# Reordering of PE transposes, DVE reciprocals and DVE low-part subtractions around the unit and half boundaries of both attention layers

A Trainium2 kernel in raw Bass, reviewed for correctness before it was run.

## The reference

~~~python
import numpy as np
import jax
import jax.numpy as jnp
def _softmax(x, axis=-1):
    return jax.nn.softmax(x, axis=axis)
def _gelu(x):
    return jax.nn.gelu(x, approximate=True)
def _silu(x):
    return jax.nn.silu(x)
def _sigmoid(x):
    return jax.nn.sigmoid(x)
def _layernorm(x, axis=-1, eps=1e-5):
    m = jnp.mean(x, axis=axis, keepdims=True)
    v = jnp.var(x, axis=axis, keepdims=True)
    return (x - m) / jnp.sqrt(v + eps)
def _scatter_add(tgt, idx, src, axis=0):
    return tgt.at[idx].add(src)
def _segment_sum(src, seg, n):
    return jax.ops.segment_sum(src, seg, n)
kernel_name = 'mk_conv_seq_d2_conv_nchw512_367a32'
def setup_inputs(seed: int = 0):
    np.random.seed(seed)
    _w = jnp.asarray
    def _rec_inputs():
        import jax
        import jax.numpy as jnp
        _gk = jax.random.key(seed)
        x = -0.0002928 + 1 * jax.random.normal(jax.random.fold_in(_gk, 1), (8, 512, 32, 32), jnp.float32)
        return x
    x = _rec_inputs()
    def _L0_conv_setup():
        import jax, jax.numpy as jnp
        import numpy as np
        NHEAD = 8
        GROUPS = 32
        EPS = 1e-05
        def group_norm(x, scale, bias):
            b, c, h, w = x.shape
            xg = x.reshape(b, GROUPS, c // GROUPS, h, w)
            mu = xg.mean(axis=(2, 3, 4), keepdims=True)
            var = xg.var(axis=(2, 3, 4), keepdims=True)
            xg = (xg - mu) * jax.lax.rsqrt(var + EPS)
            return xg.reshape(b, c, h, w) * scale[None, :, None, None] + bias[None, :, None, None]
        key = jax.random.key(seed)
        ks = jax.random.split(key, 3)
        B, C, H, W = (8, 512, 32, 32)
        s = 0.02
        return {'x': jax.random.normal(ks[0], (B, C, H, W), jnp.float32), 'gn1_scale': jnp.ones((C,), jnp.float32), 'gn1_bias': jnp.zeros((C,), jnp.float32), 'w_qkv': jax.random.normal(ks[1], (3 * C, C), jnp.float32) * s, 'b_qkv': jnp.zeros((3 * C,), jnp.float32), 'w_proj': jax.random.normal(ks[2], (C, C), jnp.float32) * s, 'b_proj': jnp.zeros((C,), jnp.float32), 'gn2_scale': jnp.ones((C,), jnp.float32), 'gn2_bias': jnp.zeros((C,), jnp.float32)}
    _L0_conv_all = _L0_conv_setup()
    _L0_conv_in = {k: v for k, v in _L0_conv_all.items() if k in ('gn1_scale', 'gn1_bias', 'w_qkv', 'b_qkv', 'w_proj', 'b_proj', 'gn2_scale', 'gn2_bias', )}
    del _L0_conv_all
    def _L1_conv_setup():
        import jax, jax.numpy as jnp
        import numpy as np
        def _weight_norm(v, g):
            return g[:, None] * v / jnp.linalg.norm(v, axis=1, keepdims=True)
        key = jax.random.key(seed)
        k0, k1, k2 = jax.random.split(key, 3)
        B, C, H, W = (4, 512, 64, 64)
        x = jax.random.normal(k0, (B, C, H, W), dtype=jnp.float32)
        v_qkv = jax.random.normal(k1, (3 * C, C), dtype=jnp.float32) * 0.02
        g_qkv = jnp.ones((3 * C,), dtype=jnp.float32)
        v_out = jax.random.normal(k2, (C, C), dtype=jnp.float32) * 0.02
        g_out = jnp.ones((C,), dtype=jnp.float32)
        return {'x': x, 'v_qkv': v_qkv, 'g_qkv': g_qkv, 'v_out': v_out, 'g_out': g_out}
    _L1_conv_all = _L1_conv_setup()
    _L1_conv_in = {k: v for k, v in _L1_conv_all.items() if k in ('v_qkv', 'g_qkv', 'v_out', 'g_out', )}
    del _L1_conv_all
    return {
        "x": x,
        "L0_conv_gn1_scale": _L0_conv_in["gn1_scale"],
        "L0_conv_gn1_bias": _L0_conv_in["gn1_bias"],
        "L0_conv_w_qkv": _L0_conv_in["w_qkv"],
        "L0_conv_b_qkv": _L0_conv_in["b_qkv"],
        "L0_conv_w_proj": _L0_conv_in["w_proj"],
        "L0_conv_b_proj": _L0_conv_in["b_proj"],
        "L0_conv_gn2_scale": _L0_conv_in["gn2_scale"],
        "L0_conv_gn2_bias": _L0_conv_in["gn2_bias"],
        "L1_conv_v_qkv": _L1_conv_in["v_qkv"],
        "L1_conv_g_qkv": _L1_conv_in["g_qkv"],
        "L1_conv_v_out": _L1_conv_in["v_out"],
        "L1_conv_g_out": _L1_conv_in["g_out"],
    }
def reference(x, L0_conv_gn1_scale, L0_conv_gn1_bias, L0_conv_w_qkv, L0_conv_b_qkv, L0_conv_w_proj, L0_conv_b_proj, L0_conv_gn2_scale, L0_conv_gn2_bias, L1_conv_v_qkv, L1_conv_g_qkv, L1_conv_v_out, L1_conv_g_out):
    import jax
    import jax.numpy as jnp
    def _L0_conv_ref(x, gn1_scale, gn1_bias, w_qkv, b_qkv, w_proj, b_proj, gn2_scale, gn2_bias):
        import jax, jax.numpy as jnp
        import numpy as np
        NHEAD = 8
        GROUPS = 32
        EPS = 1e-05
        def group_norm(x, scale, bias):
            b, c, h, w = x.shape
            xg = x.reshape(b, GROUPS, c // GROUPS, h, w)
            mu = xg.mean(axis=(2, 3, 4), keepdims=True)
            var = xg.var(axis=(2, 3, 4), keepdims=True)
            xg = (xg - mu) * jax.lax.rsqrt(var + EPS)
            return xg.reshape(b, c, h, w) * scale[None, :, None, None] + bias[None, :, None, None]
        b, c, h, w = x.shape
        n = h * w
        ch = c // NHEAD
        hn = group_norm(x, gn1_scale, gn1_bias)
        qkv = jnp.einsum('bchw,oc->bohw', hn, w_qkv) + b_qkv[None, :, None, None]
        qkv = qkv.reshape(b * NHEAD, 3 * ch, n)
        q, k, v = jnp.split(qkv, 3, axis=1)
        scale = ch ** (-0.25)
        wgt = jnp.einsum('bct,bcs->bts', q * scale, k * scale)
        wgt = jax.nn.softmax(wgt, axis=-1)
        a = jnp.einsum('bts,bcs->bct', wgt, v).reshape(b, c, h, w)
        out = jnp.einsum('bchw,oc->bohw', a, w_proj) + b_proj[None, :, None, None]
        out = group_norm(out, gn2_scale, gn2_bias)
        return x + out
    def _L1_conv_ref(x, v_qkv, g_qkv, v_out, g_out):
        import jax, jax.numpy as jnp
        import numpy as np
        def _weight_norm(v, g):
            return g[:, None] * v / jnp.linalg.norm(v, axis=1, keepdims=True)
        B, C, H, W = x.shape
        w_qkv = _weight_norm(v_qkv, g_qkv)
        w_out = _weight_norm(v_out, g_out)
        xt = x.reshape(B, C, H * W)
        qkv = jnp.einsum('oc,bcn->bon', w_qkv, xt)
        rms = jnp.sqrt(jnp.mean(jnp.square(qkv), axis=1, keepdims=True)) + 0.0001
        qkv = qkv / rms
        q, k, v = jnp.split(qkv, 3, axis=1)
        scores = jnp.einsum('bci,bcj->bij', q, k) * C ** (-0.5)
        attn = jax.nn.softmax(scores, axis=-1)
        h = jnp.einsum('bij,bcj->bci', attn, v)
        h = jnp.einsum('oc,bcn->bon', w_out, h).reshape(B, C, H, W)
        return (x + h) * 2.0 ** (-0.5)
    def _gn(v, G=32, eps=1e-5):
        B_, C_, H_, W_ = v.shape
        g = v.reshape(B_, G, C_ // G, H_, W_)
        m = jnp.mean(g, axis=(2, 3, 4), keepdims=True)
        s = jnp.var(g, axis=(2, 3, 4), keepdims=True)
        return ((g - m) / jnp.sqrt(s + eps)).reshape(v.shape)
    def _ln_c(v, eps=1e-6):
        m = jnp.mean(v, axis=1, keepdims=True)
        s = jnp.var(v, axis=1, keepdims=True)
        return (v - m) / jnp.sqrt(s + eps)
    def _ln_t(v, eps=1e-5):
        m = jnp.mean(v, axis=-1, keepdims=True)
        s = jnp.var(v, axis=-1, keepdims=True)
        return (v - m) / jnp.sqrt(s + eps)
    def _to_tokens(v):
        B_, C_, H_, W_ = v.shape
        return v.reshape(B_, C_, H_ * W_).transpose(0, 2, 1)
    def _from_tokens(t, like):
        B_, C_, H_, W_ = like.shape
        return t.transpose(0, 2, 1).reshape(B_, C_, H_, W_)
    x = _L0_conv_ref(x, L0_conv_gn1_scale, L0_conv_gn1_bias, L0_conv_w_qkv, L0_conv_b_qkv, L0_conv_w_proj, L0_conv_b_proj, L0_conv_gn2_scale, L0_conv_gn2_bias)
    x = _L1_conv_ref(x, L1_conv_v_qkv, L1_conv_g_qkv, L1_conv_v_out, L1_conv_g_out)
    return x
_drawn_inputs = setup_inputs
def setup_inputs(seed=0):
    import zlib
    import numpy as np
    out = dict(_drawn_inputs(seed))
    spreads = {'L0_conv_gn1_scale': (1.0, 0.6),
     'L0_conv_gn1_bias': (0.0, 0.1),
     'L0_conv_b_qkv': (0.0, 0.1),
     'L0_conv_b_proj': (0.0, 0.1),
     'L0_conv_gn2_scale': (1.0, 0.2),
     'L0_conv_gn2_bias': (0.0, 0.1),
     'L1_conv_g_qkv': (1.0, 0.2),
     'L1_conv_g_out': (1.0, 0.2)}
    factors = {}
    for name, (base, spread) in spreads.items():
        noise = np.random.default_rng([zlib.crc32(name.encode()), seed]).standard_normal(out[name].shape)
        drawn = base * np.exp(spread * noise) if base else spread * noise
        out[name] = jnp.asarray(drawn.astype(out[name].dtype))
    for name, factor in factors.items():
        out[name] = (out[name] * factor).astype(out[name].dtype)
    return out
~~~

## The kernel before

This version passed the check below.

Parts that the change does not touch are left out, as marked.

~~~python
import concourse.bass as bass
from concourse import mybir
from contextlib import ExitStack
B, C, N = 8, 512, 1024
HEADS = 8
CH = C // HEADS
P = 128
KB = C // P
NT = N // P
HALF = 512
PAIRS = HEADS // 2
UNITS0 = HEADS * 2
UNITS = UNITS0 + 2
STEPS0 = 4 * UNITS0
GN_EPS = 1e-5
RMS_EPS = 1e-4
RES = 2.0 ** -0.5
f32 = mybir.dt.float32
f32r = mybir.dt.float32r
ACT = mybir.ActivationFunctionType
ALU = mybir.AluOpType
AX = mybir.AxisListType
QK_STEPS = (5, 7, 9, 11)
def qk_part(step):
    if step % 16 in QK_STEPS and step < STEPS0 - 16:
        return 4 * (step // 16 + 1) + QK_STEPS.index(step % 16)
    return None
def a_parts(step):
    return [divmod(i, 2) for i, at in enumerate(A_STEPS) if at == step]
def last_values(step):
    return {0: NT - 2, 3: NT - 1}.get(step)
A_STEPS = (47, 49, 51, 53, 57, 60)
BIG = [("qk", j) for j in range(4)] + [("v", i) for i in range(3)]
for _step in range(STEPS0):
    if qk_part(_step) is not None:
        BIG.append(("qk", qk_part(_step)))
    BIG.append(("s", _step))
BIG += [("proj", k) for k in range(KB)] + [("gna", 0), ("gnb", 0)] + [("g", k) for k in range(KB)]
BIG += [("y", 0), ("y", 1), ("y", 2), ("y", 3), ("u", 0), ("u", 1), ("u", 2), ("r", 0)]
BIG += [("u", s) for s in range(3, NT)] + [("s1", t) for t in range(5)]
BIG += [("gna", 1), ("s1", 5), ("gnb", 1), ("s1", 6), ("s1", 7)]
NBIG = len(BIG)
assert NBIG % 2 == 0
HI = [key for key in BIG if key[0] in ("v", "qk", "y", "u")]
BIG_LAST = [key for key in BIG if key not in (("gna", 1), ("gnb", 1))]
SETUP_BIG = 3 * KB
BIG_BASE = SETUP_BIG
DVE_LINKS = 16
SCALE0 = float(CH) ** -0.5
SCALE1 = float(C) ** -0.5
XC_PARTS = [(0, slice(0, HALF)), (0, slice(HALF, N))] + [(k, slice(0, N)) for k in range(1, KB)]
LAG = 5
CREDIT = 1
def build(nc, x, wv_t, wp_t, wqk_t, v_qkv, v_out, wo_t, vecs, consts, out):
    ctx = ExitStack()
    with ctx:
        def sb(name, shape, dt=f32):
            return ctx.enter_context(nc.sbuf_tensor(name, shape, dt))
        def ps(name, cols):
            return ctx.enter_context(nc.psum_tensor(name, [P, cols], f32))
        def sem(name):
            return ctx.enter_context(nc.semaphore(name))
        d_wv = nc.dram_tensor("d_wv", [P, 4096], f32)
        d_wp = nc.dram_tensor("d_wp", [P, 4096], f32)
        d_qk = nc.dram_tensor("d_qk", [PAIRS, P, 2048], f32)
        d_g = nc.dram_tensor("d_g", [P, 4096], f32)
        d_m = nc.dram_tensor("d_m", [P, 4096], f32)
        d_u = nc.dram_tensor("d_u", [P, 4096], f32)
        X = sb("X", [P, KB, N])
        XA = sb("XA", [P, KB, N])
        HH = sb("HH", [P, KB, N], f32r)
        HL = sb("HL", [P, KB, N], f32r)
        VT = sb("VT", [P, NT, N], f32r)
        ST = sb("ST", [P, 10, N], f32r)
        PB = sb("PB", [P, 8, N])
        PT = sb("PT", [P, 4, 2, HALF], f32r)
        W = [sb("W0", [P, 4096], f32r), sb("W1", [P, 4096], f32r)]
        RB = sb("RB", [P, N])
# ... lines 79 to 100 left out
        def pt_slot(u, s):
            if u < UNITS0:
                return PT[:, s % 4, :, :]
            if s < 4:
# ... lines 105 to 227 left out
        def _(sp):
# ... lines 229 to 279 left out
            def body(b, last):
# ... lines 281 to 302 left out
                sp.dma_start(W[1][:].bitcast(f32), d_m[:]).then_inc(s_ld_m, 16)
                if not last:
                    sp.wait_ge(s_xc_ready, (b + 1) * len(XC_PARTS))
                    sp.wait_ge(s_xc_hi, (b + 1) * len(XC_PARTS))
# ... lines 307 to 310 left out
                sp.dma_start(W[0][:].bitcast(f32), d_u[:]).then_inc(s_ld_u, 16)
                if not last:
                    sp.wait_ge(s_big_full, big_count(b, ("y", KB - 1)))
                    own_wait(sp)
                    sp.dma_start(w_qk(0).rearrange("p h k n -> p (h k n)").bitcast(f32), d_qk[0])\
                      .then_inc(ld_qk[0], 16)
                    sp.wait_ge(s_big_full, big_count(b, ("u", NT - 1)))
                    own_wait(sp)
                    sp.dma_start(W[0][:].bitcast(f32), d_wv[:]).then_inc(s_ld_wv, 16)
# ... lines 320 to 328 left out
        def _(pe):
# ... lines 330 to 337 left out
            def group_means(n, tile, bias, done):
                pe.wait_ge(s_gn_mean, n)
                last = mm(tile[:, 0:KB], gavg[:], mv[:, :, 0], start=True, stop=bias is None)
                if bias is not None:
                    last = mm(tile[:, 0:KB], gavg[:], bias, start=False, stop=True)
                last.then_inc(done, 1)
# ... lines 344 to 377 left out
            def body(b, last_batch):
# ... lines 379 to 396 left out
                def project_last_v(s):
                    if s == NT - 2:
                        pe.wait_ge(s_y_out, b * 8 + CREDIT)
                    split_product(ops[s % 2][:], lambda h, k: (HH, HL)[h][:, k, P * s:P * s + P],
# ... lines 401 to 419 left out
                def values0(n):
# ... lines 421 to 427 left out
                    for part in range(2):
                        last = mm(ops[u % 2][:], VT[:, s, P * (u // 2):P * (u // 2) + P], pt_slot(u, s)[:, part, :],
                                  start=(s == 0 and part == 0), stop=(s == 7 and part == 1))
                    if s == 7:
                        last.then_inc(s_o_full, 1)
                def scores0(u, tb):
                    head = u // 2 % 2
                    if tb == 0 and u % 2 == 0:
                        pe.wait_ge((s_stack_a, s_stack_b)[head], (b * PAIRS + u // 4 + 1) * 96)
                    t = released(("s", 4 * u + tb))
# ... lines 438 to 447 left out
                for i in range(3):
                    project_v(i)
                for step in range(STEPS0 + LAG):
                    u, tb, n = step // 4, step % 4, 2 * (step - LAG)
                    if qk_part(step) is not None:
                        project_qk(qk_part(step))
                    if step < STEPS0:
                        scores0(u, tb)
                    if last_values(step):
# ... lines 457 to 460 left out
                    if n > 0:
                        values0(n - 2)
                        values0(n - 1)
                values0(8 * UNITS0 - 2)
                values0(8 * UNITS0 - 1)
                pe.wait_ge(s_ld_wp, b * 16 + 16)
                pe.wait_ge(s_a_hi, b * 8 + 6)
                pe.wait_ge(s_a_lo, b * 6 + 6)
                def project_out(t, o, pairs):
                    for half in range(2):
                        if o == 0 and pairs == [PAIRS - 1]:
                            pe.wait_ge(s_a_hi, b * 8 + 7 + half)
                            pe.wait_ge(s_a_lo_last, b * 2 + 1 + half)
                        cols = slice(HALF * half, HALF * half + HALF)
                        for k in pairs:
                            for i, (wp, ap) in enumerate(((0, 0), (0, 1), (1, 0))):
                                last = mm(t[:, cols], w_full[1][:, wp, k, P * o:P * o + P], (HH, HL)[ap][:, k, cols],
                                          start=(k == 0 and i == 0), stop=(k == PAIRS - 1 and i == 2))
                        if half == 0 and pairs[-1] == PAIRS - 1:
                            last.then_inc(s_proj_half, 1)
                    return last
# ... lines 482 to 490 left out
                def from_x1(kind, k, slot, blocks=range(KB)):
                    t = released((kind, k))
                    for half in range(2):
                        if kind == "g" and (k or half):
                            pe.wait_ge(s_xc_lo, b * len(XC_PARTS) + k + 2)
                        elif kind == "g":
# ... lines 497 to 501 left out
                def project_vp(s):
                    t = released(("u", s))
                    split_product(t[:, 0:HALF], lambda h, k: (HH, HL)[h][:, k, P * s:P * s + P],
                                  lambda h, k: w_full[0][:, h, k, :], range(KB)).then_inc(s_big_full, 1)
                pe.wait_ge(s_ld_g, b * 16 + 16)
                for k in range(KB):
                    from_x1("g", k, 0, range(k + 1))
                pe.wait_ge(s_ld_m, b * 16 + 16)
                from_x1("y", 0, 1)
                from_x1("y", 1, 1)
                t = ops[0]
                pe.wait_ge(s_a_done, b * 16 + 16)
                pe.wait_ge(s_prod_sum, b + 1)
                for s in range(NT):
                    last = mm(t[:, s:s + 1], PB[:, 4, P * s:P * s + P], ones[:, 0:1], start=True, stop=True)
                last.then_inc(s_sum_full, 1)
                from_x1("y", 2, 1)
                from_x1("y", 3, 1)
                pe.wait_ge(s_ld_u, b * 16 + 16)
                for s in range(3):
                    project_vp(s)
                t = released(("r", 0))
                pe.wait_ge(s_diag_ready, b + 1)
                for half in range(2):
                    cols = slice(HALF * half, HALF * half + HALF)
                    last = mm(t[:, cols], ones[:], PB[:, 0, cols], start=True, stop=True)
                last.then_inc(s_big_full, 1)
                for s in range(3, NT):
                    project_vp(s)
                def scores1(i):
                    t = released(("s1", i))
                    for half in range(2):
                        cols = slice(HALF * half, HALF * half + HALF)
                        last = split_product(t[:, cols], lambda h, k: ST[:, 4 * h + k, P * i:P * i + P],
                                             lambda h, k: (HH, HL)[h][:, k, cols], range(KB))
                    last.then_inc(s_big_full, 1)
                def values1(c, e, s):
                    use = 4 * c + e
                    if s == 0:
                        if use >= 2:
                            pe.wait_ge(s_y_out, b * 8 + use - 1 + CREDIT)
                    if e < 2:
                        pe.wait_ge(s_pt_ready, b * 144 + 8 * (UNITS0 + c) + s + 1)
                    ptb = pt_slot(UNITS0 + c, s)
                    for i, (vp, pp) in enumerate(((0, 0), (0, 1), (1, 0))):
                        col = HALF * vp + P * e
                        last = mm(ops[use % 2][:], VT[:, s, col:col + P], ptb[:, pp, :],
                                  start=(s == 0 and i == 0), stop=(s == 7 and i == 2))
                    if s == 7:
                        last.then_inc(s_o_full, 1)
                pe.wait_ge(s_y_ready, b * 4 + 4)
                for i in range(4):
                    scores1(i)
                pe.wait_ge(s_vp_ready, b * 8 + 8)
                for c in range(2):
                    for tb in range(4):
                        if c == 0:
                            scores1(4 + tb)
                            if tb == 0 and not last_batch:
                                group_means(2 * b + 3, released(("gna", 1)), None, s_big_full)
                            if tb == 1 and not last_batch:
                                group_vars(2 * b + 3, released(("gnb", 1)), s_big_full)
                        transposes(UNITS0 + c, 2 * tb)
                        transposes(UNITS0 + c, 2 * tb + 1)
                        if tb:
                            for s in (2 * tb - 2, 2 * tb - 1):
                                values1(c, 0, s)
                                values1(c, 1, s)
                    for s in (6, 7):
                        values1(c, 0, s)
                        values1(c, 1, s)
                    for e in (2, 3):
                        for s in range(8):
                            values1(c, e, s)
            each_batch(pe, body)
        @block.scalar
        def _(act):
            act_fn = nc.scalar.activation
            def square_sums(n, src, col):
                if n > 1:
                    act.wait_ge(s_square_sum, n - 1)
                act_fn(RB[:, 0:HALF], src, ACT.Square, accum_out=ssq[:, col:col + 1]).then_inc(s_square_sum, 1)
            def product_hi(i):
                act.wait_ge(s_big_full, i + 1)
                if i == 2 * KB:
                    act.wait_ge(s_const_set, 1)
                for cols, factor in product_parts(i):
                    at = HALF * (i % KB)
                    last = act_fn(product_stage(i // KB)[:, at + cols.start:at + cols.stop], big[i % 2][:, cols],
                                  ACT.Copy, scale=factor)
                last.then_inc(s_prod_hi, 1)
            act.wait_ge(s_in_l1v, 4 * 16)
            for j in range(4):
                square_sums(j + 1, w1_block(8 + j), 8 + j)
            act.wait_ge(s_in_l1, 8 * 16)
            for j in range(8):
                square_sums(j + 5, w1_block(j), j)
                if j == 4:
                    product_hi(0)
            product_hi(1)
            act.wait_ge(s_in_vout, 16)
            for j in range(4):
                square_sums(j + 13, XA[:, j // 2, HALF * (j % 2):HALF * (j % 2 + 1)], 12 + j)
            product_hi(2)
            product_hi(3)
            act.wait_ge(s_in_l0, 32)
            for w, src in ((W[0], X[:, 0:2, :]), (W[1], X[:, 2:4, :])):
                act_fn(w[:, 0:2048], src.rearrange("p a n -> p (a n)"), ACT.Copy).then_inc(s_split_hi, 1)
            act.wait_ge(s_in_qk, 16 * PAIRS)
            for i in range(PAIRS):
                if i % 2 == 0:
                    product_hi(KB + i // 2)
                for part, factor in ((0, SCALE0), (1, 1.0)):
                    last = act_fn(qk_part_of(VT[:, 2 * i, :], part), qk_part_of(wqk_stage(i), part),
                                  ACT.Copy, scale=factor)
                last.then_inc(s_split_hi, 1)
            product_hi(KB + 2)
            product_hi(KB + 3)
            product_hi(2 * KB)
            product_hi(2 * KB + 1)
            def norm_hi(n):
                for k in range(KB):
                    act.wait_ge(s_hn_f, n * 4 + k + 1)
                    act_fn(HH[:, k, :], XA[:, k, :], ACT.Copy).then_inc(s_hn_hi, 1)
            norm_hi(0)
            product_hi(2 * KB + 2)
            product_hi(2 * KB + 3)
            def body(b, last_batch):
                def full(key):
                    act.wait_ge(s_big_full, big_count(b, key))
                    return big[big_at(b, key) % 2]
                def v_hi(i):
                    t = full(("v", i))
                    act_fn(v_heads(2 * i, 2 * i + 2)[:, :, 0:4:3, :], t[:, :].rearrange("p (q x d) -> p q x d", x=2, d=CH), ACT.Copy)\
                        .then_inc(s_big_hi, 1)
                def last_v_hi(s):
# ... lines 638 to 676 left out
                for i in range(3):
                    v_hi(i)
                for step in range(STEPS0 + LAG):
                    u, tb, n = step // 4, step % 4, 2 * (step - LAG)
                    if qk_part(step) is not None:
                        qk_hi(qk_part(step))
                    if n >= 0:
                        pt_hi(n // 8, n % 8)
                        pt_hi(n // 8, n % 8 + 1)
                    if tb == 2 and u >= 2:
                        corr(u - 2, 0)
                    if tb == 0 and u >= 3:
                        corr(u - 3, 1)
                    if step < STEPS0:
                        exps(u, tb)
                    if last_values(step):
# ... lines 693 to 695 left out
                a_hi(3, 0)
                corr(UNITS0 - 1, 0)
                corr(UNITS0 - 1, 1)
                a_hi(3, 1)
                for o in range(KB):
# ... lines 701 to 718 left out
                act.wait_ge(s_diag_ready, b + 1)
                for s in range(NT):
                    t = full(("u", s))
                    act_fn(VT[:, s, 0:HALF], t[:, 0:HALF], ACT.Copy, scale=rcol[:, s:s + 1])\
# ... lines 723 to 729 left out
                for c in range(2):
                    for tb in range(4):
                        pt_hi(UNITS0 + c, 2 * tb)
                        pt_hi(UNITS0 + c, 2 * tb + 1)
                        if c == 0:
                            exps1(4 + tb)
                    if c == 0 and not last_batch:
                        norm_hi(b + 1)
            each_batch(act, body)
        @block.gpsimd
        def _(pool):
# ... lines 741 to 754 left out
            def body(b, last_batch):
# ... lines 756 to 761 left out
                def head_out(u):
                    pool.wait_ge(s_corr_done, b * 16 + u + 1)
                    pool.wait_ge(s_p_norm, b * 72 + min(4 * u + 12, 4 * UNITS0))
                    if u == UNITS0 - 2:
                        pool.wait_ge(s_a_lo, b * 6 + 6)
                    rows, pair, c = slice(64 * (u // 2 % 2), 64 * (u // 2 % 2) + 64), u // 4, u % 2
# ... lines 768 to 771 left out
                def a_lo(pair, half):
                    pool.wait_ge(s_a_hi, b * 8 + 2 * pair + half + 1)
                    cols = slice(HALF * half, HALF * half + HALF)
                    nc.gpsimd.tensor_tensor(HL[:, pair, cols], XA[:, pair, cols], HH[:, pair, cols].bitcast(f32),
                                            ALU.subtract).then_inc(s_a_lo, 1)
                for n in range(4 * UNITS0):
                    normalise(n)
                    if n % 4 == 3 and n >= 8:
                        head_out(n // 4 - 2)
                    for part in a_parts(n):
                        a_lo(*part)
                head_out(UNITS0 - 2)
                head_out(UNITS0 - 1)
                group_rstd(2 * b + 2)
                pool.wait_ge(s_coef_b, b + 1)
# ... lines 787 to 793 left out
                for i in range(8):
# ... lines 795 to 798 left out
                    nc.gpsimd.tensor_scalar(negmax[:, i:i + 1], rowmax1[:, i:i + 1], rcol[:, i:i + 1], -1.0,
                                            ALU.mult, ALU.mult).then_inc(s_neg_ready, 1)
                    if i == 6 and not last_batch:
                        group_rstd(2 * b + 3)
                    if i and i != 4:
                        normalise(64 + i - 1)
                normalise(71)
            each_batch(pool, body)
        @block.vector
        def _(dve):
            V = nc.vector
# ... lines 810 to 887 left out
                last = channel_stats(k)
            last.then_inc(s_gn_mean, 1)
            product_lo(2 * KB)
            dve.wait_ge(s_gn_mean, 1)
            dve.wait_ge(s_gn_first, 1)
            group_dev(ops[0], mv[:, :, 0])
            product_lo(2 * KB + 1)
            dve.wait_ge(s_gn_first, 2)
            group_veps(ops[1])
            group_coef_a(1, gs1)
            link(group_coef_b(gb1, 1.0))
            norm_f32()
            norm_lo(0)
            product_lo(2 * KB + 2)
            product_lo(2 * KB + 3)
            links_before = links[1]
            def body(b, last_batch):
                links[0], links[1] = links_before + b * DVE_LINKS, 0
                def at(key):
                    return big_count(b, key)
                def tile(key):
                    return big[big_at(b, key) % 2]
                def v_lo(i):
                    dve.wait_ge(s_big_hi, hi_count(b, ("v", i)))
                    v = v_heads(2 * i, 2 * i + 2)
                    V.tensor_tensor(v[:, :, 1:3, :], tile(("v", i))[:].rearrange("p (q x d) -> p q x d", x=2, d=CH),
                                    v[:, :, 0:4:3, :].bitcast(f32), ALU.subtract).then_inc(s_v_ready, 1)
                def last_v_lo(s):
                    dve.wait_ge(s_v_hi, b * 2 + s - 5)
                    v = v_heads(s, s + 1)
                    V.tensor_tensor(v[:, :, 1:3, :], ops[s % 2][:].rearrange("p (q x d) -> p q x d", x=2, d=CH),
                                    v[:, :, 0:4:3, :].bitcast(f32), ALU.subtract).then_inc(s_v_ready, 1)
                def qk_lo(j):
                    pair, what, half = j // 4, j % 4 // 2, j % 2
                    dve.wait_ge(s_big_hi, hi_count(b, ("qk", j)))
                    cols = slice(HALF * half, HALF * half + HALF)
                    V.scalar_tensor_tensor(unstacked(what, 1)[:, cols], tile(("qk", j))[:, 0:HALF],
                                           (bq, bk)[what][:, pair:pair + 1],
                                           unstacked(what, 0)[:, cols].bitcast(f32), ALU.add, ALU.subtract)\
                     .then_inc(s_nat_ready, 1)
                def row_max(u, tb):
                    i = 4 * (u % 2) + tb
                    dve.wait_ge(s_big_full, at(("s", 4 * u + tb)))
                    V.tensor_reduce(negmax[:, i:i + 1], tile(("s", 4 * u + tb))[:], axis=AX.X, op=ALU.max,
                                    negate=True).then_inc(s_row_max, 1)
                def recip(u, tb):
                    i = 4 * (u % 2) + tb
                    dve.wait_ge(s_exp_done, b * 72 + 4 * u + tb + 1)
                    V.reciprocal(rinv[:, i:i + 1], rowsum[:, i:i + 1]).then_inc(s_recip_done, 1)
                def pt_lo(u, s):
                    n = 8 * u + s
                    dve.wait_ge(s_pt_hi, b * 144 + n + 1)
                    V.tensor_tensor(pt_slot(u, s)[:, 1, :], tps[n % 2][:], pt_slot(u, s)[:, 0, :].bitcast(f32),
                                    ALU.subtract).then_inc(s_pt_ready, 1)
                for j in range(4):
                    qk_lo(j)
                for i in range(3):
                    v_lo(i)
                for step in range(STEPS0 + LAG):
                    u, tb, n = step // 4, step % 4, 2 * (step - LAG)
                    if qk_part(step) is not None:
                        qk_lo(qk_part(step))
                    if step < STEPS0:
                        row_max(u, tb)
                    if last_values(step - 1):
                        last_v_lo(last_values(step - 1))
                    if 1 <= step <= STEPS0:
                        recip((step - 1) // 4, (step - 1) % 4)
                    if n >= 0:
                        pt_lo(n // 8, n % 8)
                        pt_lo(n // 8, n % 8 + 1)
                for half in range(2):
                    dve.wait_ge(s_a_hi, b * 8 + 7 + half)
                    cols = slice(HALF * half, HALF * half + HALF)
                    V.tensor_tensor(HL[:, 3, cols], XA[:, 3, cols], HH[:, 3, cols].bitcast(f32), ALU.subtract)\
                     .then_inc(s_a_lo_last, 1)
                for k in range(KB):
                    dve.wait_ge(s_proj_half, b * 4 + k + 1)
                    V.bn_stats(stats[:, k, 0:6], tile(("proj", k))[:, 0:HALF]).then_inc(s_pr_stats, 1)
                    dve.wait_ge(s_big_full, at(("proj", k)))
                    V.bn_stats(stats[:, k, 6:12], tile(("proj", k))[:, HALF:N]).then_inc(s_pr_stats, 1)
                    dve.wait_ge(s_pr_stats, b * 8 + 2 * k + 2)
                    own_wait(dve)
                    last = V.bn_aggr(mv[:, k, :], stats[:, k, :])
                last.then_inc(s_gn_mean, 1)
                dve.wait_ge(s_gn_mean, 2 * b + 2)
                link(V.tensor_tensor(cmean, mv[:, :, 0], bp, ALU.add))
                dve.wait_ge(s_big_full, at(("gna", 0)))
                group_dev(tile(("gna", 0)), cmean)
                dve.wait_ge(s_big_full, at(("gnb", 0)))
                group_veps(tile(("gnb", 0)))
                group_coef_a(2 * b + 2, gs2)
                group_coef_b(gb2, RES).then_inc(s_coef_b, 1)
                dve.wait_ge(s_x_res, b * 16 + 16)
                for i, (k, cols) in enumerate(XC_PARTS):
                    V.scalar_tensor_tensor(XA[:, k, cols], XA[:, k, cols], coefA[:, k:k + 1], X[:, k, cols],
                                           ALU.mult, ALU.add).then_inc(s_res_sum, 1)
                    if i >= 2:
                        xc_lo(b, i - 2)
                xc_lo(b, len(XC_PARTS) - 2)
                xc_lo(b, len(XC_PARTS) - 1)
                for k in range(KB):
                    dve.wait_ge(s_big_full, at(("g", k)))
                    V.tensor_tensor(PB[:, 4 + k, :], tile(("g", k))[:], X[:, k, :], ALU.mult)\
                     .then_inc(s_prod_ready, 1)
                    if k:
                        dve.wait_ge(s_prod_ready, b * 4 + k + 1)
                        if k > 1:
                            dve.wait_ge(s_dve_step, links[0] + links[1])
                        total = V.tensor_tensor(PB[:, 4, :], PB[:, 4, :], PB[:, 4 + k, :], ALU.add)
                        if k < KB - 1:
                            total.then_inc(s_dve_step, 1)
                            links[1] += 1
                total.then_inc(s_prod_sum, 1)
                def y_lo(k):
                    dve.wait_ge(s_big_hi, hi_count(b, ("y", k)))
                    V.tensor_tensor(ST[:, 4 + k, :], tile(("y", k))[:], ST[:, k, :].bitcast(f32), ALU.subtract)\
                     .then_inc(s_y_ready, 1)
                def vp_lo(s):
                    dve.wait_ge(s_big_hi, hi_count(b, ("u", s)))
                    V.scalar_tensor_tensor(VT[:, s, HALF:N], tile(("u", s))[:, 0:HALF], rcol[:, s:s + 1],
                                           VT[:, s, 0:HALF].bitcast(f32), ALU.mult, ALU.subtract)\
                     .then_inc(s_vp_ready, 1)
                y_lo(0)
                y_lo(1)
                dve.wait_ge(s_sum_full, b + 1)
                V.tensor_scalar(mean_sq, ops[0][:, 0:8], 1.0 / (3 * C * RES * RES), 0.0, ALU.mult, ALU.max)\
                 .then_inc(s_ms_done, 1)
                dve.wait_ge(s_rms_done, b + 1)
                link(V.tensor_scalar(rms, rms, RMS_EPS, RES, ALU.add, ALU.mult))
                link(V.reciprocal(rcol, rms))
                for s in range(NT):
                    last = V.tensor_scalar(PB[:, 0, P * s:P * s + P], ident[:], rcol[:, s:s + 1], None, ALU.mult)
                last.then_inc(s_diag_ready, 1)
                y_lo(2)
                y_lo(3)
                for s in range(3):
                    vp_lo(s)
                dve.wait_ge(s_big_full, at(("r", 0)))
                V.tensor_copy(RB[:], tile(("r", 0))[:]).then_inc(s_r_ready, 1)
                for s in range(3, NT):
                    vp_lo(s)
                def scaled_max(i):
                    dve.wait_ge(s_big_full, at(("s1", i)))
                    if i == 0:
                        dve.wait_ge(s_r_ready, b + 1)
                    own_wait(dve)
                    V.tensor_tensor_reduce(out=PB[:, i, :], in0=tile(("s1", i))[:], in1=RB[:], scale=1.0,
                                           scalar=NEG, op0=ALU.mult, op1=ALU.max,
                                           accum_out=rowmax1[:, i:i + 1]).then_inc(s_s1_ready, 1)
                def recip1(i):
                    dve.wait_ge(s_exp_done, b * 72 + 64 + i + 1)
                    V.reciprocal(rinv[:, i:i + 1], rowsum[:, i:i + 1]).then_inc(s_recip_done, 1)
                def layer_out(j):
                    c, e = j // 4, j % 4
                    dve.wait_ge(s_o_full, b * 24 + UNITS0 + j + 1 + CREDIT)
                    xs = X[:, e, HALF * c:HALF * c + HALF]
                    V.scalar_tensor_tensor(xs, ops[j % 2][:], wscale[:, 12 + e:13 + e], xs, ALU.mult, ALU.add)\
                     .then_inc(s_y_out, 1)
                for i in range(4):
                    scaled_max(i)
                    if i:
                        recip1(i - 1)
                    if not last_batch:
                        if i == 0:
                            dve.wait_ge(s_x_next, (b + 2) * 16)
                        last = channel_stats(i)
                if not last_batch:
                    last.then_inc(s_gn_mean, 1)
                recip1(3)
                for tb in range(4):
                    scaled_max(4 + tb)
                    if not last_batch and tb == 0:
                        dve.wait_ge(s_gn_mean, 2 * b + 3)
                        dve.wait_ge(s_big_full, at(("gna", 1)))
                        group_dev(tile(("gna", 1)), mv[:, :, 0])
                    if not last_batch and tb == 2:
                        dve.wait_ge(s_big_full, at(("gnb", 1)))
                        group_veps(tile(("gnb", 1)))
                    pt_lo(UNITS0, 2 * tb)
                    pt_lo(UNITS0, 2 * tb + 1)
                    recip1(4 + tb)
                    if not last_batch and tb == 2:
                        group_coef_a(2 * b + 3, gs1)
                        group_coef_b(gb1, 1.0).then_inc(s_dve_step, 1)
                        links[1] += 1
                layer_out(0)
                layer_out(1)
                if not last_batch:
                    dve.wait_ge(s_dve_step, links[0] + links[1])
                    norm_f32()
                layer_out(2)
                if not last_batch:
                    norm_lo(b + 1)
                layer_out(3)
                for s in range(NT):
                    pt_lo(UNITS0 + 1, s)
                for j in range(4, 8):
                    layer_out(j)
                if not last_batch:
                    assert links[1] == DVE_LINKS, links[1]
            def xc_lo(b, i):
                k, cols = XC_PARTS[i]
                dve.wait_ge(s_xc_hi, b * len(XC_PARTS) + i + 1)
                dve.wait_ge(s_xc_ready, b * len(XC_PARTS) + i + 1)
                V.tensor_tensor(HL[:, k, cols], X[:, k, cols], HH[:, k, cols].bitcast(f32), ALU.subtract)\
                 .then_inc(s_xc_lo, 1)
            each_batch(dve, body)
NEG = -3.0e38
def kernel(**inputs):
    import numpy as np
    import concourse.bacc as bacc
    from concourse.bass_utils import run_bass_kernel_spmd
    nc = bacc.Bacc("TRN2", target_bir_lowering=False, num_devices=1, dynamic_dma_scratch_size=1024)
    g = {k: np.asarray(v) for k, v in inputs.items()}
    def blocks(w_t, cols):
        return np.ascontiguousarray(w_t.reshape(KB, P, cols).transpose(1, 0, 2).reshape(P, KB * cols))
    def columns(v):
        return v.reshape(-1, P).T
    w = g["L0_conv_w_qkv"].reshape(HEADS, 3, CH, C)
    bqkv = g["L0_conv_b_qkv"].reshape(HEADS, 3, CH)
    wqk = [blocks(np.concatenate([w[2 * p:2 * p + 2, j].reshape(P, C) for j in (0, 1)]).T, 2 * P) for p in range(PAIRS)]
    arrays = {
        "x": g["x"].reshape(B, C, N),
        "wv_t": blocks(w[:, 2].reshape(C, C).T, C),
        "wp_t": blocks(g["L0_conv_w_proj"].T, C),
        "wqk_t": np.stack(wqk),
        "v_qkv": g["L1_conv_v_qkv"].reshape(12, P, C),
        "v_out": blocks(g["L1_conv_v_out"], C),
        "wo_t": blocks(g["L1_conv_v_out"].T, C),
        "vecs": np.concatenate([columns(bqkv[:, j].reshape(C)) for j in range(3)]
                               + [columns(g[k]) for k in ("L0_conv_gn1_scale", "L0_conv_gn1_bias", "L0_conv_gn2_scale",
                                                          "L0_conv_gn2_bias", "L0_conv_b_proj", "L1_conv_g_qkv",
                                                          "L1_conv_g_out")], axis=1),
        "consts": np.stack([np.eye(P, dtype=np.float32),
                            np.kron(np.eye(P // 16), np.full((16, 16), 1 / 16)).astype(np.float32)]),
    }
    arrays = {f"in_{k}": np.ascontiguousarray(v) for k, v in arrays.items()}
    aps = [nc.dram_tensor(k, v.shape, f32, kind="ExternalInput").ap() for k, v in arrays.items()]
    out = nc.dram_tensor("out", (B, C, N), f32, kind="ExternalOutput").ap()
    build(nc, *aps, out)
    r = run_bass_kernel_spmd(nc, [arrays], core_ids=[0])
    return r.results[0]["out"].reshape(B, C, 32, 32)
~~~

## The change

The change shortens stalls at two kinds of boundary. In layer 0, when a new unit starts, DVE takes the reciprocal of the previous unit's last row sum before the new unit's first row maximum, so that Pool can normalise that block earlier. In layer 1, the first two transposes of the second column half are issued on PE just before the first half's last value products. The matching `pt_lo` calls move ahead of `layer_out(3)`, so that the second half's operands are ready when PE reaches it.

~~~diff
--- before.py
+++ after.py
@@ -560,10 +560,11 @@
                             if tb == 0 and not last_batch:
                                 group_means(2 * b + 3, released(("gna", 1)), None, s_big_full)
                             if tb == 1 and not last_batch:
                                 group_vars(2 * b + 3, released(("gnb", 1)), s_big_full)
-                        transposes(UNITS0 + c, 2 * tb)
-                        transposes(UNITS0 + c, 2 * tb + 1)
+                        if (c, tb) != (1, 0):
+                            transposes(UNITS0 + c, 2 * tb)
+                            transposes(UNITS0 + c, 2 * tb + 1)
                         if tb:
                             for s in (2 * tb - 2, 2 * tb - 1):
                                 values1(c, 0, s)
                                 values1(c, 1, s)
@@ -571,8 +572,11 @@
                         values1(c, 0, s)
                         values1(c, 1, s)
                     for e in (2, 3):
                         for s in range(8):
+                            if (c, e, s) == (0, 3, 6):
+                                transposes(UNITS0 + 1, 0)
+                                transposes(UNITS0 + 1, 1)
                             values1(c, e, s)
             each_batch(pe, body)
         @block.scalar
         def _(act):
@@ -946,13 +950,15 @@
                 for step in range(STEPS0 + LAG):
                     u, tb, n = step // 4, step % 4, 2 * (step - LAG)
                     if qk_part(step) is not None:
                         qk_lo(qk_part(step))
+                    if tb == 0 and step >= 8:
+                        recip((step - 1) // 4, (step - 1) % 4)
                     if step < STEPS0:
                         row_max(u, tb)
                     if last_values(step - 1):
                         last_v_lo(last_values(step - 1))
-                    if 1 <= step <= STEPS0:
+                    if 1 <= step < STEPS0 and not (tb == 0 and step >= 8):
                         recip((step - 1) // 4, (step - 1) % 4)
                     if n >= 0:
                         pt_lo(n // 8, n % 8)
                         pt_lo(n // 8, n % 8 + 1)
@@ -1078,10 +1084,12 @@
                     norm_f32()
                 layer_out(2)
                 if not last_batch:
                     norm_lo(b + 1)
+                pt_lo(UNITS0 + 1, 0)
+                pt_lo(UNITS0 + 1, 1)
                 layer_out(3)
-                for s in range(NT):
+                for s in range(2, NT):
                     pt_lo(UNITS0 + 1, s)
                 for j in range(4, 8):
                     layer_out(j)
                 if not last_batch:
~~~

## The check

The check is the build for the chip, then a run in the instruction-level simulator with its race detector on. The run must end, and the outputs must be finite and agree with the reference within bounds. The ways it can end:

A. it passes
B. a data race: two accesses to the same memory (SBUF, PSUM or DRAM) that nothing orders, a PSUM bank conflict among them
C. a semaphore race: a wait that different increments can meet, or an increment or clear that is not ordered with a wait and can change what the wait sees
D. deadlock or hang: instructions wait on each other for ever, whether the build finds the cycle, the simulator stops, or the run times out
E. NaN or inf turns up in an output or on the way
F. wrong values: finite, but they differ from the reference by more than the check allows
G. a read of memory that was never written or still holds another tile's data, or an access out of bounds
H. the build refuses the kernel: no space, an operand or instruction that the hardware rules do not allow, or a check of the builder such as low-precision accumulation
I. the chip stops the program with an error

## The review, before the run

**DVE reciprocal schedule in layer 0 (least trusted).** The loop is `for step in range(STEPS0 + LAG)`. With `STEPS0 = 64` and `LAG = 5`, steps run from 0 to 68.

The old guard was `1 <= step <= STEPS0`. It issued `recip` for indices 0 to 63, one for each `exps(u, tb)`.

The new code has two guards:
- The later one, `1 <= step < STEPS0 and not (tb == 0 and step >= 8)`, covers steps 1 to 63 except 8, 12, ..., 60.
- The earlier one, `if tb == 0 and step >= 8`, covers 8, 12, ..., 60 and 64. Step 64 correctly gives `recip(15, 3)`.

The earlier guard has no upper bound. Step 68 also has `tb == 0`, so it issues `recip(67 // 4, 67 % 4) = recip(16, 3)`, a 65th reciprocal that no layer-0 block needs.

That call executes `dve.wait_ge(s_exp_done, b * 72 + 4 * u + tb + 1)`, which in batch 0 is a wait for 68. Layer 0 supplies only 64 increments, because ACT runs `exps(u, tb)` under `step < STEPS0`. Increments 65 to 72 belong to `exps1`, as `recip1` shows with `b * 72 + 64 + i + 1`. The value 68 therefore needs `exps1(3)`.

**Can `exps1(3)` happen while DVE waits?** It cannot.
- It needs the negated maximum that Pool builds from `rowmax1`. Column 3 of that is written by `scaled_max(3)`, far later in the DVE program.
- PE is blocked much earlier. `project_out` waits `s_a_lo_last`, which DVE increments only after this loop.
- In step 68 itself, `pt_lo(15, 6)` and `pt_lo(15, 7)` come after the extra `recip`. The last `s_pt_ready` increments of unit 15 are therefore missing, and unit 15's value product cannot finish.

DVE executes its stream in order, so nothing passes the wait. DVE waits on ACT, ACT waits on PE and Pool, and both wait on DVE. This happens in batch 0, before any output is stored.

**Moved reciprocals, steps 8 to 64.** `recip` for `step - 1` waits for `exps(step - 1)`, which depends on `row_max(step - 1)`, already issued. No cycle arises. `row_max` and `recip` write different slices (`negmax`, `rinv`). The `negmax` column reused by `row_max(step)` was last read by the exponent eight steps earlier, which the reciprocal waits already order. `last_v_lo` falls at steps 1 and 4, where the old order is kept.

**PE transposes in layer 1.** The pair (17, 0), (17, 1) is skipped at `(c, tb) == (1, 0)` and issued once at `(c, e, s) == (0, 3, 6)`, so the count and order of transposes are unchanged. If units 16 and 17 share slots, slots 0 and 1 were last read by `values1(0, 3, 0)` and `values1(0, 3, 1)`, earlier in the same PE stream. `pt_hi` still follows the transposes.

**DVE `pt_lo` in layer 1.** `pt_lo(17, 0)` and `pt_lo(17, 1)` are issued once each, and `range(2, NT)` covers the rest. The `s_pt_ready` order is unchanged. They need ACT's `pt_hi(17, 0..1)`, which follows `norm_hi(b + 1)`, and that is fed by the earlier `norm_f32()`. The transposes precede the end of use 3 on PE, so waiting for them before `layer_out(3)` closes no loop.

**Link counts.** No `s_dve_step` increment moved, so `assert links[1] == DVE_LINKS` still holds.

**Shapes, dtypes, numerics.** These are unchanged. `recip(16, 3)` would index column 3, which is in bounds, so the build has no operand to refuse.

The `s_exp_done` wait at step 68 decides the outcome. Earlier accesses keep their ordering, so a race report before the stall is unlikely.

Chances: A 2%, B 1%, C 1%, D 94%, E 0.5%, F 0.5%, G 0.5%, H 0.3%, I 0.2%.

Forecast: D.

## The result

The version deadlocked.

~~~text
DeadlockException: Deadlock detected!
simulate(): machine quiescent with 10 timeline(s) still parked — deadlock:
  core 0 I-10762: parked on SemWait { wait: SyncWait { sync_type: semaphore, id: 142, ant_name: Some("exp_done"), wait_mode: sem_ge_reg, wait_value: None, wait_reg: Some("DVE_tmp_10759") }, receive_overhead_ns: 7 }
  core 0 I-10764: parked on DeviceAcquire { device: Engine { engine: DVE, component: WAIT_STAGE }, role: OTHER, parts: DeviceParts { mask: 65535, mode: 0 } }
  core 0 I-234: parked on SemWait { wait: SyncWait { sync_type: semaphore, id: 131, ant_name: Some("big_full"), wait_mode: sem_ge_reg, wait_value: None, wait_reg: Some("SP_tmp_231") }, receive_overhead_ns: 0 }
  core 0 I-2699: parked on DeviceAcquire { device: Engine { engine: PE, component: WAIT_STAGE }, role: OTHER, parts: DeviceParts { mask: 65535, mode: 0 } }
  core 0 I-2699: parked on SemWait { wait: SyncWait { sync_type: semaphore, id: 139, ant_name: Some("pt_ready"), wait_mode: sem_ge_reg, wait_value: None, wait_reg: Some("PE_tmp_2696") }, receive_overhead_ns: 29 }
  core 0 I-2700: parked on DeviceAcquire { device: Engine { engine: PE, component: WAIT_STAGE }, role: OTHER, parts: DeviceParts { mask: 65535, mode: 0 } }
  core 0 I-2702: parked on DeviceAcquire { device: Engine { engine: PE, component: WAIT_STAGE }, role: OTHER, parts: DeviceParts { mask: 65535, mode: 0 } }
  core 0 I-7639: parked on SemWait { wait: SyncWait { sync_type: semaphore, id: 140, ant_name: Some("o_full"), wait_mode: sem_ge_reg, wait_value: None, wait_reg: Some("Activation_tmp_7636") }, receive_overhead_ns: 4 }
  core 0 I-9054: parked on SemWait { wait: SyncWait { sync_type: semaphore, id: 145, ant_name: Some("corr_done"), wait_mode: sem_ge_reg, wait_value: None, wait_reg: Some("Pool_tmp_9051") }, receive_overhead_ns: 8 }
  Core 0: ACT waits for PE, PE waits for DVE, DVE waits for ACT.
  The program has branches, so an instruction said to be still to come may never run.
  Core 0: ACT is stuck at I-7639 (EventSemaphore, just before kernel.py:671): o_full (Sem140) is 16 and must be >= 17. PE I-956 (Matmult, kernel.py:429) adds 1 on each pass of its loop, and PE is stuck in that loop at I-2699; 47 more instructions would add to it.
  Core 0: PE is stuck at I-2699 (Matmult, kernel.py:429): pt_ready (Sem139) is 126 and must be >= 127. DVE I-9746 (TensorTensor, kernel.py:944) adds 1 on each pass of its loop, and DVE is stuck in that loop at I-10762; 287 more instructions would add to it.
[cut]
~~~

## The repair

A later version passed the same check. Against the failing version:

~~~diff
--- before.py
+++ after.py
@@ -945,19 +945,19 @@
                                     ALU.subtract).then_inc(s_pt_ready, 1)
                 for j in range(4):
                     qk_lo(j)
                 for i in range(3):
                     v_lo(i)
                 for step in range(STEPS0 + LAG):
                     u, tb, n = step // 4, step % 4, 2 * (step - LAG)
                     if qk_part(step) is not None:
                         qk_lo(qk_part(step))
-                    if tb == 0 and step >= 8:
+                    if tb == 0 and 8 <= step <= STEPS0:
                         recip((step - 1) // 4, (step - 1) % 4)
                     if step < STEPS0:
                         row_max(u, tb)
                     if last_values(step - 1):
                         last_v_lo(last_values(step - 1))
                     if 1 <= step < STEPS0 and not (tb == 0 and step >= 8):
                         recip((step - 1) // 4, (step - 1) % 4)
                     if n >= 0:
                         pt_lo(n // 8, n % 8)
~~~

## Why

**The fault.** The change splits the layer-0 reciprocals over two guards. The new first guard is `if tb == 0 and step >= 8`. It stands in a loop over `range(STEPS0 + LAG)`, that is steps 0 to 68 with `STEPS0 = 64` and `LAG = 5`. The guard holds at steps 8, 12, ..., 60, 64 and also at 68, because 68 % 4 is 0. The old guard `1 <= step <= STEPS0` stopped at 64, which gives `recip(15, 3)`, the last layer-0 block. On DVE, the old code made only `pt_lo` calls in the drain steps 65 to 68.

At step 68 the call is `recip(67 // 4, 67 % 4)`, or `recip(16, 3)`. Its wait is `dve.wait_ge(s_exp_done, b * 72 + 4 * u + tb + 1)`, which is 68 in batch 0. Layer 0 calls `exps` only under `step < STEPS0`, so 64 times. The offset in `recip1`, `b * 72 + 64 + i + 1`, assigns 65 to 72 to `exps1`, so 68 belongs to `exps1(3)`.

**Code order on each engine.**
- DVE: in step 68, `recip(16, 3)` stands before `pt_lo(15, 6)` and `pt_lo(15, 7)`, since n = 2 * (68 - 5) = 126.
- PE: the loop ends with `values0(124)` and `values0(125)`. Then comes `values0(8 * UNITS0 - 2)`, which is `values0(126)`, and then `values0(127)`, which completes unit 15. The layer-1 scores come much later.
- ACT: after the loop come `a_hi(3, 0)`, `corr(UNITS0 - 1, ...)` and `a_hi(3, 1)`. The `exps1` calls come later.

**How the message follows.** DVE has finished `pt_lo` 0 to 125, so `pt_ready` is 126. PE's next product needs 127, as the tool prints. Unit 15's product is therefore unfinished. `o_full` holds 16, which fits the `CREDIT` of 1 plus units 0 to 14, and ACT needs 17, which fits unit 15. ACT cannot reach `exps1`, so `exp_done` never reaches 68. These counts place the stop in batch 0. The tool states the same cycle: "ACT waits for PE, PE waits for DVE, DVE waits for ACT."

Pool, parked on `corr_done`, and SP, parked on `big_full`, are outside the cycle the tool names.

**The repair.** It changes one line, to `if tb == 0 and 8 <= step <= STEPS0:`. Step 68 drops out and step 64 stays. The two guards together then cover steps 1 to 64 once each, which gives 64 reciprocals for 64 `exps`.

This is a cure. The surplus call is gone, not merely its wait. The call would also have added a 65th increment to `s_recip_done` and rewritten `rinv` column 3, so weakening the wait alone would have left the counts wrong (not run).

The PE transposes moved to `(0, 3, 6)`, the `pt_lo` calls moved before `layer_out(3)` and `range(2, NT)` are untouched by the repair and stand in the passing version. They have nothing to do with the fault.

**Not settled.** The output is cut before any line giving the current and required values of `exp_done`. The 68 and the 64 come from the code, and the increment inside `exps` is in lines left out. Which call makes ACT's `o_full` wait is also in lines left out.

## On a chip

Yes, a chip would hang too: the cycle runs through ordinary semaphore waits on engines that each follow their own instruction stream, and no value in it depends on timing. This rests on the code and on the Trainium skill's "Debugging Trainium Hangs", which lists an unsatisfiable set of semaphore waits as a cause of kernel hangs; no chip run is shown.

## The review in hindsight

The forecast was right. The deciding step was to run the new guard to the end of the loop: "The earlier guard has no upper bound. Step 68 also has `tb == 0`". The review then compared the wait value 68 with the 64 increments layer 0 supplies. It also saw that `pt_lo(15, 6)` and `pt_lo(15, 7)` stand behind the surplus call, which matches `pt_ready` stopping at 126.

Two details differ from the state at the stop. "PE is blocked much earlier. `project_out` waits `s_a_lo_last`" names a place PE never reached: it stopped at `values0(126)`, ahead of `project_out`. The wait it names is real, and as a reason why `exps1(3)` cannot run it holds. The review's next bullet does name the unfinished value product.

"ACT waits on PE and Pool, and both wait on DVE" puts Pool into the cycle. The tool shows Pool parked on `corr_done` and names only ACT, PE and DVE. The printed `head_out` calls after Pool's loop wait on `s_corr_done`, which by its name comes from ACT's `corr`, so at this point Pool waits for ACT.

## What to carry to other kernels

When one guard in a loop with drain steps is split in two, list the trips each new guard accepts up to the last drain step, and check that the union equals the old set and that no trip is accepted twice. A modulus test such as `tb == 0` can also fire in the drain, and then needs the upper bound of the guard it replaces. For every surplus call found, compare its wait value with the increments the producer can make before it needs this engine again, and look at what stands behind the call in the same in-order stream.
